# A change to a kernel

A Trainium2 kernel in Tile for eight cores. Each change is traced through the code before it is run; then its result is given, and at the end why.

## The inputs

From the reference program:

~~~python
kernel_name = 'mk_adj_resnorm_d4_adj_r2_82d9f9'
~~~

The reference program's inputs, by name, type and shape, before any split over the cores:

~~~text
x: bfloat16 [4096, 64]
adj: bfloat16 [4096, 4096]
L0_gnn_weight: bfloat16 [64, 64]
L0_gnn_bias: bfloat16 [64]
L1_gnn_W1: bfloat16 [64, 64]
L1_gnn_wih1: bfloat16 [192, 64]
L1_gnn_whh1: bfloat16 [192, 64]
L1_gnn_bih1: bfloat16 [192]
L1_gnn_bhh1: bfloat16 [192]
L1_gnn_W2: bfloat16 [64, 64]
L1_gnn_wih2: bfloat16 [192, 64]
L1_gnn_whh2: bfloat16 [192, 64]
L1_gnn_bih2: bfloat16 [192]
L1_gnn_bhh2: bfloat16 [192]
L2_gnn_W: bfloat16 [64, 64]
L3_gnn_W: bfloat16 [64, 128]
~~~

## The kernel

This version passes the check below.

~~~python
import ml_dtypes
import numpy as np
import concourse.bass as bass
import concourse.tile as tile
from concourse import mybir
DT = mybir.dt
ALU = mybir.AluOpType
AF = mybir.ActivationFunctionType
AX = mybir.AxisListType
ET = mybir.EngineType
NB = 8
CUT = 100.0
EPS = 1e-5
def input_shard_spec():
    return {"adj": (("core_a", "core_b", "hbm"), None)}
def kernel(tc, ins, outs):
    nc = tc.nc
    bf, f32, i16 = DT.bfloat16, DT.float32, DT.int16
    x, adj = ins["x"], ins["adj"]
    out = outs[0]
    pe = nc.tensor
    eye = np.eye(128, dtype=np.float32)
    tri = np.zeros((128, 128), dtype=np.float32)
    for p in range(128):
        tri[p, :p] = -128.0
    own = 128.0 * CUT * eye
    cen = np.kron(np.eye(2), np.eye(64) - 1.0 / 64.0).astype(np.float32)
    sel = np.zeros((128, 512), dtype=np.float32)
    for row, slot in ((0, 0), (1, 1), (2, 2), (3, 0), (4, 1), (5, 3)):
        sel[row, 128 * slot : 128 * slot + 128] = 1.0
    consts_np = np.concatenate(
        [tri + own, -128.0 - tri - own, eye, cen, sel], axis=1
    ).astype(ml_dtypes.bfloat16)
    consts_d = nc.inline_tensor(consts_np, name="consts_np")
    with (
        tc.sbuf_pool(name="big", bufs=1) as big,
        tc.sbuf_pool(name="l0", bufs=6) as l0,
        tc.sbuf_pool(name="l0m", bufs=8) as l0m,
        tc.sbuf_pool(name="lw", bufs=2) as lw,
        tc.psum_pool(name="ps", bufs=1) as psp,
    ):
        banks = [psp.tile([128, 512], f32, name=f"bank{i}") for i in range(8)]
        consts = big.tile([128, 1024], bf, name="consts")
        triw = consts[:, 0:128]
        lowu = consts[:, 128:256]
        ident = consts[:, 256:384]
        cenw = consts[:, 384:512]
        selw = consts[:, 512:1024]
        onesw = big.tile([128, 128], bf, name="onesw")
        nc.vector.memset(onesw[:], -128.0)
        nc.scalar.preload_act_table(AF.Abs_reciprocal_sqrt)
        xall = big.tile([128, NB, 4, 64], bf, name="xall")
        adjT = [big.tile([128, 4, 512], bf, name=f"adjT{a}") for a in range(NB)]
        sync_order = tc.manual_schedule(engines={ET.SP})
        sync_order.__enter__()
        nc.scalar.dma_start(out=consts[:, 0:256], in_=consts_d[:, 0:256])
        def load_adj(a, lo=0, hi=4):
            nc.sync.dma_start_transpose(
                out=adjT[a][:, lo:hi, :], in_=adj[:, 512 * a + 128 * lo : 512 * a + 128 * hi]
            )
        load_adj(7, 2, 4)
        load_adj(7, 0, 2)
        for a in (6, 5, 4, 3):
            load_adj(a)
        def load_x(lo):
            nc.sync.dma_start(
                out=xall[:, lo : lo + 4],
                in_=x[512 * lo : 512 * lo + 2048, :].rearrange("(a t p) f -> p a t f", a=4, p=128),
            )
        xown = big.tile([128, 4, 64], bf, name="xown")
        pid = nc.scalar.partition_id()
        zt = big.tile([128, 512], bf, name="zt")
        nc.vector.memset(zt[:], 0.0)
        ones32 = big.tile([128, 32], bf, name="ones32")
        nc.vector.memset(ones32[:], 1.0)
        epst = big.tile([128, 1], f32, name="epst")
        nc.vector.memset(epst[:], EPS)
        mhalf = big.tile([128, 1], f32, name="mhalf")
        nc.vector.memset(mhalf[:], -0.5)
        gath = [[big.tile([128, NB, 64], bf, name=f"gath{k}{t}")[:] for t in range(4)] for k in range(4)]
        gout = big.tile([128, NB, 256], bf, name="gout")
        def bd_load(name, n, src):
            t = big.tile([128, n, 128], bf, name=name)
            nc.gpsimd.memset(t[:], 0.0)
            for h in range(2):
                s = slice(64 * h, 64 * h + 64)
                nc.sync.dma_start(out=t[s, :, s], in_=src)
            return t
        load_x(4)
        load_adj(2)
        load_adj(1)
        load_x(0)
        load_adj(0)
        nc.sync.dma_start(out=consts[:, 256:1024], in_=consts_d[:, 256:1024])
        one = lambda w: w[:, :].unsqueeze(1)
        gru_in = []
        w0 = bd_load("w0", 1, one(ins["L0_gnn_weight"]))
        b0 = big.tile([128, 64], bf, name="b0")
        nc.sync.dma_start(
            out=b0[:], in_=ins["L0_gnn_bias"][:].rearrange("(o f) -> o f", o=1).to_broadcast([128, 64])
        )
        for k in (1, 2):
            wd = bd_load(f"W{k}", 1, one(ins[f"L1_gnn_W{k}"]))
            wih = bd_load(f"wih{k}", 3, ins[f"L1_gnn_wih{k}"][:, :].rearrange("(g o) f -> o g f", g=3))
            whh = bd_load(f"whh{k}", 3, ins[f"L1_gnn_whh{k}"][:, :].rearrange("(g o) f -> o g f", g=3))
            bt = big.tile([128, 2, 64], bf, name=f"bt{k}")
            nc.gpsimd.memset(bt[:], 0.0)
            for i, nm in ((0, "bih"), (3, "bhh")):
                nc.sync.dma_start(
                    out=bt[i : i + 3, :, :],
                    in_=ins[f"L1_gnn_{nm}{k}"][:].rearrange("(g f) -> g f", g=3).unsqueeze(1).to_broadcast([3, 2, 64]),
                )
            gru_in.append((wd, wih, whh, bt))
        pick_s = big.tile([128, 132], f32, name="pick_s")
        w2 = bd_load("w2", 1, one(ins["L2_gnn_W"]))
        w3 = bd_load("w3", 2, ins["L3_gnn_W"][:, :].rearrange("o (s f) -> o s f", s=2))
        sync_order.__exit__(None, None, None)
        def bview(i, n):
            return banks[i][:].bitcast(bf)[:, 0:n]
        def mm(o, lhsT, rhs, start, stop):
            pe.matmul(o, lhsT=lhsT, rhs=rhs, start=start, stop=stop, skip_group_check=True)
        def mm2(o, lhsT, rhs, start, stop):
            for h in range(2):
                half_cols = slice(64 * h, 64 * h + 64)
                mm(o[half_cols, :], lhsT[:, half_cols], rhs, start, stop)
        def tile_of(name, n):
            return big.tile([128, n], bf, name=name)
        w0c, w2c, w3c = (tile_of(n, w) for n, w in (("w0c", 128), ("w2c", 128), ("w3c", 256)))
        nc.gpsimd.memset(w0c[:], 0.0)
        nc.gpsimd.memset(w2c[:], 0.0)
        def center_w(dst, w, name):
            tot = big.tile([128, 1], f32, name=name)
            nc.vector.tensor_reduce(tot[:], w[:, 0, :], axis=AX.X, op=ALU.add)
            for h in range(2):
                s = slice(64 * h, 64 * h + 64)
                nc.vector.scalar_tensor_tensor(
                    dst[s, s], tot[s, :].to_broadcast([64, 64]), -1.0 / 64.0, w[s, 0, s], op0=ALU.mult, op1=ALU.add
                )
        def tposes(ps, srcs):
            for g, src in enumerate(srcs):
                pe.transpose(ps[:, 128 * g : 128 * g + 128], src, ident)
        gru = []
        for k in range(2):
            gru.append({n: tile_of(f"{n}{k}", w) for n, w in (("wihT", 384), ("wh", 384), ("WT", 128), ("wi", 384))})
            gru[k]["bt"] = gru_in[k][3]
        def g3(t):
            return [t[:, g, :] for g in range(3)]
        vl, M, S2, A1, W = {}, {}, {}, {}, {}
        agg0 = [banks[i][:, 0:128] for i in (5, 6)]
        CH = (0, 1, 2, 3)
        def mask(k, p=None):
            a = NB - 1 - k
            if k not in M:
                M[k] = l0m.tile([128, 4, 512], bf, name="m")
                S2[k] = l0.tile([128, 2, 512], bf, name="s2")
                W[k] = l0.tile([128, 4, 512], i16, name="w")
            sl = slice(0, 4) if p is None else slice(2 * p, 2 * p + 2)
            nc.vector.tensor_scalar(M[k][:, sl, :], adjT[a][:, sl, :], 0.0, None, op0=ALU.not_equal)
        def sums(k, p=None):
            m = M[k]
            pair = lambda q: nc.vector.tensor_tensor(S2[k][:, q, :], m[:, 2 * q, :], m[:, 2 * q + 1, :], op=ALU.add)
            if p is None and k > 3:
                nc.vector.tensor_tensor(S2[k][:], m[:, 0::2, :], m[:, 1::2, :], op=ALU.add)
            elif p != 0:
                pair(1)
                if p is None and k > 1:
                    pair(0)
            if p != 0:
                A1[k] = S2[k][:, 1, :]
                if k:
                    t = l0.tile([128, 512], bf, name="a1")
                    nc.vector.tensor_tensor(t[:], vl[k][:], S2[k][:, 1, :], op=ALU.add)
                    A1[k] = t[:]
            if p == 0 or (p is None and k == 1):
                pair(0)
            if p != 1 and k < NB - 1:
                vl[k + 1] = l0.tile([128, 512], bf, name="vl")
                nc.vector.tensor_tensor(vl[k + 1][:], A1[k], S2[k][:, 0, :], op=ALU.add)
        def relu(k, t, ch):
            nc.scalar.activation(W[k][:, t, :], ch, AF.Relu)
        def first(k, p):
            ch, t = banks[CH[(2 * k + 1 - p) % 4]][:], 2 * p + 1
            v = (vl[k][:] if k else None) if p else A1[k]
            if v is not None:
                mm2(ch, onesw[:], v, True, False)
            mm2(ch, triw, M[k][:, t, :], v is None, True)
            relu(k, t, ch)
        def second(k, p):
            ch, t = banks[CH[(2 * k + 1 - p) % 4]][:], 2 * p
            mm2(ch, lowu, M[k][:, t + 1, :], False, False)
            mm2(ch, triw, M[k][:, t, :], False, True)
            relu(k, t, ch)
        def agg(k):
            a = NB - 1 - k
            order = [(t, c) for t in (3, 2, 1, 0) for c in range(2)]
            if k == NB - 1:
                order.sort(key=lambda tc_: tc_[1])
            for t, c in order:
                for h in range(2):
                    lo = 256 * c + 128 * h
                    mm(
                        agg0[c][64 * h : 64 * h + 64, :], xall[:, a, t, :], W[k][:, t, lo : lo + 128].bitcast(bf),
                        k == 0 and t == 3, k == NB - 1 and t == 0,
                    )
        PN = [[4, 0], [2, 3]]
        def pn(c, h):
            return banks[PN[c][h]][:, 64 * c : 64 * c + 64]
        xb = big.tile([128, 4, 64], f32, name="xb")
        xsum = big.tile([128, 4], f32, name="xsum")
        xc = big.tile([128, 4, 64], bf, name="xc")
        def own_feat():
            center_w(w0c, w0, "w0sum")
            nc.vector.tensor_tensor(xb[:], xown[:], b0[:].unsqueeze(1).to_broadcast([128, 4, 64]), op=ALU.add)
            nc.vector.tensor_reduce(xsum[:], xb[:], axis=AX.X, op=ALU.add)
            nc.vector.scalar_tensor_tensor(
                xc[:], xsum[:].unsqueeze(2).to_broadcast([128, 4, 64]), -1.0 / 64.0, xb[:], op0=ALU.mult, op1=ALU.add
            )
        DPS, SCR = 7, 5
        tiles = [adjT[a][:, t, :] for a in reversed(range(NB)) for t in reversed(range(4))]
        psum, psumb = big.tile([128, 512], f32, name="psum"), big.tile([128, 512], bf, name="psumb")
        left = tiles[:8] + tiles[20:] + [psumb[:]]
        def fill(n):
            for _ in range(min(n, len(left))):
                start = len(left) == 21
                tile_ = left.pop(0)
                for g in range(4):
                    pe.matmul(
                        banks[DPS][32 * g : 32 * g + 32, 0:128], lhsT=ones32[:],
                        rhs=tile_[:, 128 * g : 128 * g + 128], start=start, stop=not left,
                        skip_group_check=True, tile_position=(0, 32 * g),
                    )
        def pool_sums():
            acc = tiles[8]
            for i in range(9, 20):
                o = psum if i < 19 else psumb
                nc.gpsimd.tensor_tensor(o[:], acc, tiles[i], op=ALU.add)
                acc = psum[:]
            nc.gpsimd.tensor_copy(pick_s[:, 0:4], ident[:, 0::32])
            nc.gpsimd.tensor_copy(pick_s[:, 4:], ident)
        pe_pool = tc.manual_schedule(engines={ET.PE, ET.Pool})
        pe_pool.__enter__()
        pool_sums()
        with tc.manual_schedule(engines={ET.Activation, ET.DVE}):
            def warm(n):
                for _ in range(n):
                    mm(banks[6][:], zt[:, 0:128], zt[:], True, True)
            warm(6)
            mask(0, 1)
            sums(0, 1)
            mask(0, 0)
            sums(0, 0)
            first(0, 1)
            first(0, 0)
            second(0, 1)
            nc.scalar.dma_start(
                out=xown[:], in_=x[bass.ds(pid * 512, 512), :].rearrange("(t p) f -> p t f", t=4)
            )
            mask(1, 1)
            mask(1, 0)
            sums(1)
            fill(4)
            for k in range(1, NB):
                first(k, 1)
                second(k - 1, 0)
                if k == 1:
                    fill(4)
                if k + 1 < NB:
                    if k < 3:
                        mask(k + 1, 1)
                        mask(k + 1, 0)
                    else:
                        mask(k + 1)
                    sums(k + 1)
                first(k, 0)
                second(k, 1)
                if k == 4:
                    for q in range(3):
                        agg(q)
                elif k > 4:
                    agg(k - 2)
            own_feat()
            second(7, 0)
            agg(6)
            for h in range(2):
                mm2(pn(0, h), ident, xc[:, h, :], True, False)
            agg(7)
            for h in range(2):
                mm2(pn(1, h), ident, xc[:, 2 + h, :], True, False)
        TF, GT, AG = (4, 6), (2, 3), (0, 1)
        cs = [slice(0, 128), slice(128, 256)]
        late_order = tc.manual_schedule(engines={ET.Activation, ET.DVE})
        late_order.__enter__()
        with tc.collective(
            replica_groups=[list(range(8))],
            shared_outs=[g for gg in gath for g in gg] + [gout[:]],
            sems=19,
        ) as cc:
            def pn_mm(c, lhsT, w, start, stop):
                for h in range(2):
                    mm2(pn(c, h), lhsT, w[:, 64 * h : 64 * h + 64], start, stop)
            def tf(c, i=0):
                return banks[TF[c]][:, 256 + 128 * i : 384 + 128 * i]
            def gt(c, i):
                return banks[GT[c]][:, 128 * i : 128 * i + 128]
            def ag(c):
                return banks[AG[c]][:, 0:128]
            def node(name):
                return big.tile([128, 2, 128], bf, name=name)
            def feat(name):
                return big.tile([128, 256], bf, name=name)
            def tmp(name, c, dt=bf):
                return lw.tile([128, 128], dt, name=f"{name}{c}")
            def half(o, h):
                return o[:, 64 * h : 64 * h + 64]
            def square(c, h, st):
                sq = lw.tile([128, 64], bf, name=f"sq{c}{h}")
                nc.scalar.activation(sq[:], pn(c, h), AF.Square, scale=0.125, accum_out=st[:, h : h + 1])
            def rsqrt(rs, st):
                nc.scalar.activation(rs, st, AF.Abs_reciprocal_sqrt, bias=epst[:])
            def send(k, t, payload):
                cc.remote_dma_broadcast_einops(
                    gath[k][t], payload, remote_sem=cc.sems[4 * k + t], repeat="R p f -> S p R f"
                )
            def norm_send(k, c, o):
                st, var, six, rs = (
                    lw.tile([128, n], f32, name=f"{nm}{c}") for nm, n in (("st", 1), ("var", 2), ("six", 6), ("rs", 2))
                )
                nc.vector.bn_stats(six[:], pn(c, 1))
                nc.vector.bn_aggr(var[:], six[:])
                square(c, 0, st)
                rsqrt(rs[:, 0:1], st[:])
                nc.vector.tensor_scalar(half(o, 0), pn(c, 0), rs[:, 0:1], None, op0=ALU.mult)
                send(k, 2 * c, half(o, 0))
                rsqrt(rs[:, 1:2], var[:, 1:2])
                nc.scalar.activation(half(o, 1), pn(c, 1), AF.Identity, scale=rs[:, 1:2])
                send(k, 2 * c + 1, half(o, 1))
            def recv(k, ts=range(4)):
                for t in ts:
                    cc.wait_inc(cc.sems[4 * k + t], 16, acquire=[gath[k][t]])
            def spmm(k, t, c, start=False, stop=False, blocks=range(NB)):
                for a in blocks:
                    for h in range(2):
                        lo = 256 * c + (h if k == 3 else 128 * h)
                        nodes = slice(lo, 256 * c + 256, 2) if k == 3 else slice(lo, lo + 128)
                        mm(
                            ag(c)[64 * h : 64 * h + 64, :], gath[k][t][:, a, :], adjT[a][:, t, nodes],
                            start and a == 0, stop and a == NB - 1,
                        )
            def to_feat(c, pairs):
                for i, (src, dst) in enumerate(pairs):
                    mm2(tf(c, i), src[:, c, :], ident, True, True)
                    (nc.vector.tensor_copy if c else nc.scalar.copy)(dst[:, cs[c]], tf(c, i))
            scale0 = float(2.0 ** (127 - CUT))
            agg0s = feat("agg0s")
            nc.vector.tensor_scalar_mul(agg0s[:, cs[0]], agg0[0], scale0)
            nc.scalar.mul(agg0s[:, cs[1]], agg0[1], scale0)
            x1, x1T = node("x1"), feat("x1T")
            for c in range(2):
                pn_mm(c, agg0s[:, cs[c]], w0c[:], False, True)
                norm_send(0, c, x1[:, c, :])
            PN[:] = [[4, 6], [4, 6]]
            recv(0)
            nc.scalar.preload_act_table(AF.Sigmoid)
            def prep(k):
                wd, wih, whh, _ = gru_in[k]
                tposes(bview(SCR, 896), g3(whh) + [wd[:, 0, :]] + g3(wih))
            def prep_copies(k):
                g = gru[k]
                nc.vector.tensor_copy(g["WT"][:], bview(SCR, 512)[:, 384:512])
                nc.vector.tensor_copy(g["wihT"][:], bview(SCR, 896)[:, 512:896])
                nc.vector.tensor_copy(g["wh"][:], bview(SCR, 384))
            def prep_wi(k):
                mm2(banks[SCR][:, 0:384], gru[k]["WT"][:], gru[k]["wihT"][:], True, True)
                nc.scalar.copy(gru[k]["wi"][:], banks[SCR][:, 0:384])
            prep(0)
            prep_copies(0)
            def gn(c, i):
                return banks[AG[c]][:, 128 + 128 * i : 256 + 128 * i]
            def biases(k, c, parts=(0, 1)):
                bias = gru[k]["bt"][:].rearrange("o h f -> o (h f)")
                if 0 in parts:
                    mm2(banks[GT[c]][:, 0:256], bias, selw[:, 0:256], True, False)
                if 1 in parts:
                    mm2(banks[AG[c]][:, 128:384], bias, selw[:, 256:512], True, False)
            def gru_pre(k, c, hT):
                g = gru[k]
                for o, j in ((gt(c, 0), 0), (gt(c, 1), 1), (gn(c, 1), 2)):
                    mm2(o, g["wh"][:, 128 * j : 128 * j + 128], hT[:, cs[c]], False, j == 2)
            def gate_mm(k, c, j, ags):
                o = (gt(c, 0), gt(c, 1), gn(c, 0))[j]
                mm2(o, gru[k]["wi"][:, 128 * j : 128 * j + 128], ags[:], False, True)
            def gru_layer(k, hT, work):
                ags, r, z, omz, t1, t2, zx, n, t3 = (
                    [tmp(nm, c, dt) for c in range(2)]
                    for nm, dt in (
                        ("ags", bf), ("r", f32), ("z", bf), ("omz", bf), ("t1", f32), ("t2", f32), ("zx", bf),
                        ("n", bf), ("t3", bf),
                    )
                )
                def gates(c, between=None):
                    gate_mm(k, c, 0, ags[c])
                    if between:
                        between()
                    gate_mm(k, c, 1, ags[c])
                    gate_mm(k, c, 2, ags[c])
                    nc.scalar.activation(r[c][:], gt(c, 0), AF.Sigmoid)
                    nc.scalar.activation(z[c][:], gt(c, 1), AF.Sigmoid)
                    nc.scalar.activation(omz[c][:], gt(c, 1), AF.Sigmoid, scale=-1.0)
                def mul1(c):
                    nc.vector.tensor_tensor(t1[c][:], r[c][:], gn(c, 1), op=ALU.mult)
                def add2(c):
                    nc.vector.tensor_tensor(t2[c][:], t1[c][:], gn(c, 0), op=ALU.add)
                    nc.scalar.activation(n[c][:], t2[c][:], AF.Tanh)
                def mulz(c):
                    (nc.vector if c else nc.gpsimd).tensor_tensor(zx[c][:], z[c][:], hT[:, cs[c]], op=ALU.mult)
                def mul3(c):
                    nc.vector.tensor_tensor(t3[c][:], omz[c][:], n[c][:], op=ALU.mult)
                if k == 0:
                    spmm(k, 0, 0)
                spmm(k, 1, 0)
                work(0)
                spmm(k, 0, 1)
                work(1)
                gru_pre(k, 0, hT)
                spmm(k, 2, 0)
                gru_pre(k, 1, hT)
                work("b")
                spmm(k, 3, 0, stop=True)
                nc.vector.tensor_copy(ags[0][:], ag(0))
                spmm(k, 1, 1)
                gates(0)
                mulz(0)
                spmm(k, 2, 1)
                spmm(k, 3, 1, stop=True)
                mul1(0)
                add2(0)
                nc.vector.tensor_copy(ags[1][:], ag(1))
                work("c")
                mul3(0)
                if k == 0:
                    pn_mm(0, zx[0][:], ident, True, False)
                gates(1, (lambda: pn_mm(0, t3[0][:], ident, False, True)) if k == 0 else None)
                work("d")
                yield t3[0], zx[0], lambda: mul1(1), lambda: add2(1)
                mulz(1)
                work("e")
                work("f")
                mul3(1)
                if k == 0:
                    pn_mm(1, zx[1][:], ident, True, False)
                    pn_mm(1, t3[1][:], ident, False, True)
                    spmm(1, 0, 0, blocks=range(2, NB))
                yield t3[1], zx[1], None, None
            def work_a(i):
                if i in (0, 1):
                    biases(0, i, (0,))
                    to_feat(i, [(x1, x1T)])
                elif i == "b":
                    prep_wi(0)
                elif i == "d":
                    prep(1)
                elif i == "e":
                    for c in range(2):
                        biases(1, c)
                    recv(1, (0,))
                    spmm(1, 0, 0, blocks=range(2))
                    mm2(banks[DPS][:, 128:512], gru[1]["WT"][:], gru[1]["wihT"][:], True, True)
            fill(13)
            for c in range(2):
                biases(0, c, (1,))
            h1, h1T = node("h1"), feat("h1T")
            for c, (_, _, more1, more2) in enumerate(gru_layer(0, x1T, work_a)):
                for h in range(2):
                    nc.vector.tensor_scalar(half(h1[:, c, :], h), pn(c, h), 0.0, None, op0=ALU.max)
                    send(1, 2 * c + h, half(h1[:, c, :], h))
                if c == 0:
                    nc.scalar.copy(gru[1]["WT"][:], bview(SCR, 512)[:, 384:512])
                    more1()
                    more2()
                    nc.vector.tensor_copy(gru[1]["wihT"][:], bview(SCR, 896)[:, 512:896])
            recv(1, (1, 2, 3))
            nc.vector.tensor_copy(gru[1]["wh"][:], bview(SCR, 384))
            degs = big.tile([128, 128], f32, name="degs")
            deg, dcl, dsq, dnode, rdn = (
                big.tile([128, 4], f32, name=n) for n in ("deg", "dcl", "dsq", "dnode", "rdn")
            )
            dnb, rdb = (big.tile([128, 4, 64], f32, name=n) for n in ("dnb", "rdb"))
            rdeg, dinv = (big.tile([128, 256], f32, name=n) for n in ("rdeg", "dinv"))
            nc.vector.tensor_copy(degs[:], banks[DPS][:, 0:128])
            center_w(w2c, w2, "w2sum")
            def spread(bank, b, step):
                for c in range(2):
                    for g in range(2):
                        for h in range(2):
                            lo = 256 + 128 * c + 64 * g
                            if step == 1:
                                src, nodes = b[:, 2 * c + h, :], slice(4 + 64 * g, 68 + 64 * g)
                            else:
                                src, nodes = b[:, 2 * c + g, :], slice(4 + h, 132, 2)
                            mm(banks[bank][64 * h : 64 * h + 64, lo : lo + 64], src, pick_s[:, nodes], True, True)
            def work_b(i):
                if i in (0, 1):
                    to_feat(i, [(h1, h1T)])
                elif i == "b":
                    nc.scalar.copy(gru[1]["wi"][:], banks[DPS][:, 128:512])
                elif i == "c":
                    mm(banks[DPS][:, 0:4], degs[:], pick_s[:, 0:4], True, True)
                elif i == "f":
                    scale2(0, rsp, (0,))
                elif i == "e":
                    nc.vector.tensor_copy(dnb[:], dnode[:].unsqueeze(2).to_broadcast([128, 4, 64]))
                    spread(DPS, dnb, 1)
                elif i == "d":
                    for c in range(2):
                        pn_mm(c, x1T[:, cs[c]], cenw, c == 0, False)
            def idle2(n):
                for _ in range(n):
                    mm2(banks[GT[0]][:], zt[:, 0:128], zt[:], True, True)
            x2, y2 = node("x2"), node("y2")
            def tf2(c, j, n=1):
                return banks[GT[c]][:, 256 + 128 * j : 256 + 128 * (j + n)]
            def turn2(c, j):
                mm2(tf2(c, j), (y2, x2)[j][:, c, :], ident, True, True)
            rsp = big.tile([128, 2], f32, name="rsp")
            def scale2(c, rs, hs=(0, 1)):
                for h in hs:
                    t = 2 * c + h
                    nc.vector.scalar_tensor_tensor(
                        half(y2[:, c, :], h), pn(c, h), rs[:, h : h + 1],
                        dnode[:, t : t + 1].to_broadcast([128, 64]), op0=ALU.mult, op1=ALU.mult,
                    )
                    send(2, t, half(y2[:, c, :], h))
            def own2(c, rs):
                for h in range(2):
                    nc.vector.tensor_scalar(half(x2[:, c, :], h), pn(c, h), rs[:, h : h + 1], None, op0=ALU.mult)
            for c, (t3, zx, more1, more2) in enumerate(gru_layer(1, h1T, work_b)):
                hp, hr = tmp("hp", c), tmp("hr", c)
                if c:
                    nc.scalar.preload_act_table(AF.Abs_reciprocal_sqrt)
                else:
                    nc.vector.tensor_scalar(dcl[:], banks[DPS][:, 0:4], 1.0, 1e-35, op0=ALU.add, op1=ALU.max)
                    nc.gpsimd.tensor_tensor(dsq[:], dcl[:], mhalf[:].to_broadcast([128, 4]), op=ALU.pow)
                nc.vector.tensor_tensor(hp[:], t3[:], zx[:], op=ALU.add)
                if c:
                    scale2(0, rsp, (1,))
                if c == 0:
                    nc.vector.tensor_scalar(deg[:], banks[DPS][:, 0:4], 1.0, None, op0=ALU.add)
                nc.vector.tensor_scalar(hr[:], hp[:], 0.0, None, op0=ALU.max)
                pn_mm(c, hr[:], cenw, False, True)
                if c == 0:
                    idle2(2)
                    for i in range(2):
                        mm2(banks[GT[1]][:, 128 * i : 128 * i + 128], w3[:, i, :], cenw, True, True)
                    idle2(2)
                    more1()
                    six, var = lw.tile([128, 2, 6], f32, name="six"), lw.tile([128, 2, 2], f32, name="var")
                    for h in range(2):
                        nc.vector.bn_stats(six[:, h, :], pn(0, h))
                    for h in range(2):
                        nc.vector.bn_aggr(var[:, h, :], six[:, h, :])
                    ve = lw.tile([128, 2], f32, name="ve")
                    for h in range(2):
                        nc.vector.tensor_scalar(ve[:, h : h + 1], var[:, h, 1:2], EPS, None, op0=ALU.add)
                    for h in range(2):
                        nc.gpsimd.tensor_tensor(rsp[:, h : h + 1], ve[:, h : h + 1], mhalf[:], op=ALU.pow)
                    more2()
                    nc.vector.scalar_tensor_tensor(dnode[:], deg[:], 0.0, dsq[:], op0=ALU.is_gt, op1=ALU.mult)
            st, var, six, rs = (
                lw.tile([128, n], f32, name=nm) for nm, n in (("st2", 1), ("var2", 2), ("six2", 6), ("rs2", 2))
            )
            nc.vector.bn_stats(six[:], pn(1, 1))
            nc.vector.bn_aggr(var[:], six[:])
            square(1, 0, st)
            rsqrt(rs[:, 0:1], st[:])
            rsqrt(rs[:, 1:2], var[:, 1:2])
            scale2(1, rs)
            own2(0, rsp)
            own2(1, rs)
            nc.vector.tensor_copy(dinv[:], banks[DPS][:, 256:512])
            nc.vector.reciprocal(rdn[:], deg[:])
            nc.vector.tensor_copy(rdb[:], rdn[:].unsqueeze(2).to_broadcast([128, 4, 64]))
            xyT = [big.tile([128, 2, 128], bf, name=f"xyT{c}") for c in range(2)]
            recv(2)
            def tail(k, scale, hook, post, late=lambda c: None):
                a = [tmp("ags", c) for c in range(2)]
                spmm(k, 0, 0, True)
                spmm(k, 1, 0)
                hook(0)
                spmm(k, 0, 1, True)
                hook(1)
                spmm(k, 2, 0)
                hook(2)
                spmm(k, 3, 0, stop=True)
                nc.vector.tensor_tensor(a[0][:], ag(0), scale[:, cs[0]], op=ALU.mult)
                spmm(k, 1, 1)
                hook(3)
                post(0, a[0])
                spmm(k, 2, 1)
                spmm(k, 3, 1, stop=True)
                nc.vector.tensor_tensor(a[1][:], ag(1), scale[:, cs[1]], op=ALU.mult)
                late(0)
                if k == 2:
                    spread(SCR, rdb, 2)
                else:
                    mm2(banks[AG[0]][:], zt[:, 0:128], zt[:], True, True)
                post(1, a[1])
                late(1)
            def own_mm(c):
                mm2(ag(c), ident, xyT[c][:, 0, :], False, False)
                pn_mm(c, xyT[c][:, 1, :], cenw, c == 0, False)
            def pre2(i):
                if i == 0:
                    turn2(0, 0)
                    nc.scalar.copy(xyT[0][:, 0, :], tf2(0, 0))
                elif i == 1:
                    turn2(0, 1)
                    nc.scalar.copy(xyT[0][:, 1, :], tf2(0, 1))
                elif i == 2:
                    turn2(1, 0)
                    turn2(1, 1)
                    nc.vector.tensor_copy(xyT[1][:].rearrange("p i n -> p (i n)"), tf2(1, 0, 2))
                    own_mm(0)
                elif i == 3:
                    own_mm(1)
            x3, x3T = node("x3"), feat("x3T")
            def post2(c, a):
                pn_mm(c, a[:], w2c[:], False, True)
                norm_send(3, c, x3[:, c, :])
            tail(2, dinv, pre2, post2)
            recv(3)
            def rows(c, u):
                bank = ((4, 2, 6, 6), (5, 3, 7, 7))[c][u]
                lo = 64 if u == 3 else 0
                return banks[bank][64 * c : 64 * c + 64, lo : lo + 64]
            def rows4(c, feats, w, start, stop):
                for u in (2, 3, 0, 1):
                    mm(rows(c, u), feats[:, u // 2 :: 2], half(w, u % 2), start and u != 3, stop)
            def pre3(i):
                if i < 2:
                    for g in range(2):
                        for h in range(2):
                            mm(
                                tf(i)[64 * h : 64 * h + 64, 64 * g : 64 * g + 64], half(x3[:, i, :], g),
                                ident[:, h::2], True, True,
                            )
                    (nc.vector.tensor_copy if i else nc.scalar.copy)(x3T[:, cs[i]], tf(i))
                elif i == 2:
                    nc.scalar.copy(rdeg[:], banks[SCR][:, 256:512])
                    for c in range(2):
                        rows4(c, x3T[:, cs[c]], w3c[:, 0:128], True, False)
            x4 = big.tile([128, 256], bf, name="x4")
            st4 = big.tile([128, 4, 2], f32, name="st4")
            six4 = big.tile([128, 2, 6], f32, name="six4")
            rs4 = big.tile([128, 4], f32, name="rs4")
            sq4 = big.tile([128, 64], bf, name="sq4")
            def post3(c, a):
                rows4(c, a[:], w3c[:, 128:256], False, True)
                q = slice(64 * c, 64 * c + 64)
                for h in range(2):
                    nc.scalar.activation(
                        sq4[q, :], rows(c, h), AF.Square, scale=0.125, accum_out=st4[q, h, 1:2]
                    )
                    nc.vector.bn_stats(six4[q, h, :], rows(c, 2 + h))
                for h in range(2):
                    nc.vector.bn_aggr(st4[q, 2 + h, :], six4[q, h, :])
                for h in range(2):
                    u = slice(2 * h, 2 * h + 2)
                    nc.scalar.activation(rs4[q, u], st4[q, u, 1], AF.Abs_reciprocal_sqrt, bias=epst[q, :])
                nc.scalar.activation(x4[q, 0:64], rows(c, 0), AF.Identity, scale=rs4[q, 0:1])
            def send3(c):
                q = slice(64 * c, 64 * c + 64)
                nc.vector.tensor_scalar(x4[q, 64:128], rows(c, 1), rs4[q, 1:2], None, op0=ALU.mult)
                nc.vector.tensor_tensor(
                    x4[q, 128:256].rearrange("p (h f) -> p h f", h=2),
                    banks[(6, 7)[c]][q, 0:128].rearrange("p (h f) -> p h f", h=2),
                    rs4[q, 2:4].unsqueeze(2).to_broadcast([64, 2, 64]), op=ALU.mult,
                )
                for t in range(1 + c):
                    b = out_part(c, t)
                    cc.remote_dma_broadcast_einops(
                        gout[b, :, :], x4[b, :], remote_sem=cc.sems[16 + c + t], repeat="R p f -> S p R f"
                    )
            def out_part(c, t):
                return slice(64 + 32 * t, 96 + 32 * t) if c else slice(0, 64)
            nc.vector.tensor_tensor(w3c[:, 0:128], banks[GT[1]][:, 0:128], cenw, op=ALU.add)
            nc.vector.tensor_copy(w3c[:, 128:256], banks[GT[1]][:, 128:256])
            tail(3, rdeg, pre3, post3, send3)
            outv = out[:, :].rearrange("(a p t) f -> p a (t f)", a=NB, p=128)
            for c, t in ((0, 0), (1, 0), (1, 1)):
                b = out_part(c, t)
                cc.wait_inc(cc.sems[16 + c + t], 16, acquire=[gout[b, :, :]])
                nc.sync.dma_start(out=outv[b], in_=gout[b, :, :])
        late_order.__exit__(None, None, None)
        pe_pool.__exit__(None, None, None)
~~~

## The check

Each version is built for the chip and then run in the instruction-level simulator with its race detector on. The run must end, and the outputs must be finite and agree with the reference within bounds. A version can fail by a data race, a semaphore race, a deadlock, NaN or inf, wrong values, a read of memory that it has not written, or a refusal by the build. The simulator fills memory that was never written with NaN and refuses most reads of bytes that still belong to an earlier tile. Tile gives a tile its slot at its first write; tiles of one tag take their slots in the order in which the code first writes them, while other ready work may be reordered; a deadlock over slots is found when the kernel is built.

## Change 1, to the kernel above

~~~diff
--- before.py
+++ after.py
@@ -154,7 +154,10 @@
                 M[k] = l0m.tile([128, 4, 512], bf, name="m")
                 S2[k] = l0.tile([128, 2, 512], bf, name="s2")
                 W[k] = l0.tile([128, 4, 512], i16, name="w")
-            sl = slice(0, 4) if p is None else slice(2 * p, 2 * p + 2)
+            on_pool = 0 < k < 4
+            sl = slice(on_pool if not p else 2, 2 if p == 0 else 4)
+            if on_pool and not p:
+                nc.gpsimd.tensor_scalar(M[k][:, 0, :], adjT[a][:, 0, :], 0.0, None, op0=ALU.not_equal)
             nc.vector.tensor_scalar(M[k][:, sl, :], adjT[a][:, sl, :], 0.0, None, op0=ALU.not_equal)
         def sums(k, p=None):
             m = M[k]
@@ -239,7 +242,6 @@
             nc.gpsimd.tensor_copy(pick_s[:, 4:], ident)
         pe_pool = tc.manual_schedule(engines={ET.PE, ET.Pool})
         pe_pool.__enter__()
-        pool_sums()
         with tc.manual_schedule(engines={ET.Activation, ET.DVE}):
             def warm(n):
                 for _ in range(n):
@@ -252,9 +254,6 @@
             first(0, 1)
             first(0, 0)
             second(0, 1)
-            nc.scalar.dma_start(
-                out=xown[:], in_=x[bass.ds(pid * 512, 512), :].rearrange("(t p) f -> p t f", t=4)
-            )
             mask(1, 1)
             mask(1, 0)
             sums(1)
@@ -274,10 +273,15 @@
                 first(k, 0)
                 second(k, 1)
                 if k == 4:
+                    pool_sums()
                     for q in range(3):
                         agg(q)
                 elif k > 4:
                     agg(k - 2)
+                if k == 5:
+                    nc.scalar.dma_start(
+                        out=xown[:], in_=x[bass.ds(pid * 512, 512), :].rearrange("(t p) f -> p t f", t=4)
+                    )
             own_feat()
             second(7, 0)
             agg(6)
~~~

### Trace

1. The diff, in order.
 - Hunk 1, `mask`: for k = 1, 2, 3 slot 0 of `M[k]` (tag "m", pool `l0m`) moves to a Pool `tensor_scalar`. The DVE slice start becomes `on_pool` or 2, and the end 2 or 4.
 - Hunk 2: `pool_sums()` leaves the head of the PE/Pool ordered region. It touches `psum`, `psumb` and `pick_s`.
 - Hunk 3: the `xown` DMA on the ACT queue leaves its place before `mask(1, 1)`.
 - Hunk 4: `pool_sums()` is called at k == 4 before the `agg` calls, and the `xown` DMA is issued at the end of trip k == 5.

2. Does every call of `mask` still cover all four slots?
 - k = 0: `mask(0, 1)` gives slice(2, 4). `mask(0, 0)` gives slice(False, 2), slots 0 and 1.
 - k = 1: `mask(1, 1)` gives slots 2 and 3. `mask(1, 0)` puts slot 0 on Pool and slice(True, 2), slot 1, on DVE.
 - k = 2 and 3: these come from loop trips k = 1 and 2, where `if k < 3` holds, so they take the same split form.
 - k = 4 to 7: `mask(k + 1)` has p None, `on_pool` False, and slice(False, 4), all slots.
 - For p None with `on_pool` True the start would be 1 and Pool would take slot 0, which is also complete, but no call does this.
 Every slot is written exactly once.

3. Are bool bounds accepted? A Python bool is an int with value 0 or 1, so `slice(True, 2)` indexes as 1:2. The DVE operand for k = 1 is [128, 1, 512] on both sides, so the shapes match.

4. Is the Pool instruction legal? Its input `adjT[a][:, 0, :]` and output `M[k][:, 0, :]` are both SBUF bf16 [128, 512]. The Trainium skill's page on PSUM forbids GpSimd only PSUM operands, and none appears here. The scalar is an immediate 0.0, and the compare yields 1.0 or 0.0 as on DVE. The Trainium skill does not list a compare as refused on GpSimd, so a small risk about the builder remains. Values are exact for an inequality against zero.

5. Who orders the two writers of `M[k]` and its readers? The writes touch different bytes: slot 0 is bytes 0 to 1023 of each partition's tile, slot 1 is 1024 to 2047. The readers of slot 0 are `pair(0)` in `sums` on DVE and `mm2(ch, triw, M[k][:, t, :], False, True)` in `second(k, 0)` with t = 0 on PE. Both are traced after the Pool write, since `sums(1)` follows `mask(1, 0)` and `second(1, 0)` comes in trip k = 2. Dependencies come from tile access history across engines, so each gets a wait on Pool. For k = 2, `sums(2)` runs `pair(1)`, then `pair(0)`, then `A1`; only `pair(0)` waits. No read is unordered.

6. Do the slots of tag "m" change? `l0m` has 8 buffers and there are 8 masks, so none is reused. The first write of `M[1]` is still the DVE write in `mask(1, 1)`. Tags "w", "s2", "vl" and "a1" keep their order of first writes. `W[6]` takes `W[0]`'s slot at `first(6, 1)` in trip k = 6, and `agg(0)` is traced at trip 4. PE order there is unchanged because `pool_sums` adds nothing to PE.

7. Can Pool and DVE wait on each other in a ring?
 - Pool, ordered part: three slot-0 masks (adjT[6], adjT[5], adjT[4]), then eleven adds and two copies.
 - The masks wait only for transposing loads on SP. Those loads (6, 5, 4, 3) stand before any `bd_load` DMA in `sync_order`, so they do not depend on a Pool memset.
 - `pool_sums` needs `ident`, loaded by the `consts[:, 256:1024]` DMA, also before `w0`'s DMAs.
 - Even with a memset of `bd_load` behind the masks in Pool order, SP has issued these loads already.
 DVE waits for Pool, Pool waits only for SP, and the needed part of SP waits for neither. There is no ring.

8. Is `psumb` written before `fill` reads it? `left` holds 8 + 12 + 1 = 21 entries. `fill(4)` before the loop and `fill(4)` at k = 1 take entries 0 to 7, `tiles[0..7]`. `fill(13)` takes 12 tiles and `psumb`, after `recv(0)`. `pool_sums` is traced at k == 4, so the read sees a writer and waits. The start test at length 21 and stop on an empty list are untouched.

9. Are the sums themselves the same? `pool_sums` reads `tiles[8]` to `tiles[19]`, i.e. adjT[5], adjT[4], adjT[3], which nothing overwrites. The running add writes `psum` from `psum` over equal element positions, and core k keeps its own 16 partitions; the read-after-write is a tracked dependency anyway. For i = 19 the result goes to `psumb`. `pick_s` is first read in `work_b("c")`, long after.

10. Does the Pool tail hold up something later? The next Pool compute is `mulz(0)` in `gru_layer(0)`, whose inputs come later; being behind twelve moves costs time only.

11. The `xown` DMA: `pid` comes from the ACT partition id before the region, on the same engine that issues the DMA. Its only reader is `own_feat()` on DVE, called after the k = 7 trip, so the write at k = 5 is traced first. ACT holds the DMA between relus, and it waits for no data. It is a plain copy on ACT beside SP transposes; the Trainium skill's DMA page says a transpose next to ordinary DMAs needs nothing.

12. DVE neighbours: the changed operands start at partition 0 as before, so no quadrant mismatch arises. Pool and DVE may contend for the shared SBUF ports, which the Trainium skill's SBUF page describes as blocking, not corruption. No tile is added, so space is unchanged.

13. Weighing: the riskiest new access is the Pool write to `M[k][:, 0, :]` read by DVE `pair(0)` and PE; it is traced before both readers and closed by the tracked tile dependency. The remaining doubt is acceptance of `not_equal` on Pool. The forecast is that the version passes.

Verdict before the run: it passes the check (chance of passing: 88 in 100).

### Result

The version was refused by the build.

~~~text
AssertionError: tensor_scalar on nc.gpsimd: op0=not_equal and op1=bypass must each be one of bypass, add, subtract, mult, max, min, is_equal, is_gt, is_ge, is_le, is_lt, the Pool engine's TENSOR_SCALAR op set (neuron-cc: NCC_IXCG966 "Instruction engine check failed (Pool)"; a bit-vector op pair is a Vector-engine-only form there, NCC_IBIR766). not_equal and the bit-vector ops run on nc.vector.tensor_scalar; divide, pow, mod and abs_max on neither engine's tensor_scalar
~~~

## Trying a fix

Steps 4 and 13 left this open as a doubt, whether Pool accepts `not_equal`, and step 4 judged the risk small. The message settles it: `op0=not_equal` is outside the Pool op set, while `op1=bypass` is in it. The line is the new `nc.gpsimd.tensor_scalar`, reached for k = 1, 2 and 3.

~~~diff
--- before.py
+++ after.py
@@ -158,5 +158,7 @@
             sl = slice(on_pool if not p else 2, 2 if p == 0 else 4)
             if on_pool and not p:
-                nc.gpsimd.tensor_scalar(M[k][:, 0, :], adjT[a][:, 0, :], 0.0, None, op0=ALU.not_equal)
+                nc.gpsimd.tensor_scalar(
+                    M[k][:, 0, :], adjT[a][:, 0, :], 0.0, 0.0, op0=ALU.is_equal, op1=ALU.is_equal
+                )
             nc.vector.tensor_scalar(M[k][:, sl, :], adjT[a][:, sl, :], 0.0, None, op0=ALU.not_equal)
         def sums(k, p=None):
~~~

Both ops are now in the printed Pool set. The first `is_equal` gives 1.0 for a zero entry and 0.0 otherwise; the second compares that with 0.0 and inverts it, so slot 0 holds what `not_equal` gave, for negative entries too. Bytes, readers and instruction count stay the same. The remaining risk is a refusal of two chained compares, or a fault in the moved sums or the moved `xown` load that the refusal hid; both look small. Chance of passing: 89 in 100.

The patched version passed the check.

The run confirms that the build takes two chained `is_equal` on Pool and that the check passes; the patched version was not run on a chip. The patch cures the fault and gives up nothing of the change: slot 0 of `M[1]` to `M[3]` stays on Pool, in the same one instruction each. The moved `pool_sums()` and `xown` DMA passed along with it, but no run tested either hunk alone.

## Why change 1 failed

The rule comes from the message: an op that `nc.vector.tensor_scalar` takes may lie outside the set that `tensor_scalar` on `nc.gpsimd` takes, and legal memory, dtype and shape do not change that. Before the change the compare stood only on `nc.vector`, and that engine choice kept it legal. Comparing with 0.0 twice is the same inequality built from an allowed op, so the mask values are unchanged.

On a chip. The build refuses this version, so no program exists and nothing reaches a chip.

The trace in hindsight. Step 4 went wrong. It checked memory and operands and closed the question of the op with "a small risk about the builder remains", giving little weight to the chance that a compare legal on DVE is refused on Pool.

No line printed before the run gives Pool's op list. What was visible is that the only `not_equal` in the passing kernel goes to `nc.vector`, while its Pool arithmetic is only `tensor_tensor` with add, mult and pow, never a `tensor_scalar`. The moved instruction was a form and op with no precedent on that engine, and deserved far more weight than a chance of passing of 88 left it.

Step 13 named the ordering of the slot 0 write as the riskiest access, with op acceptance only as remaining doubt. Steps 5, 7, 8 and 11, on ordering, the ring, `psumb` and `xown`, agree with the pass of the patched version, since the patch changes only the ops and the second scalar of the Pool write, not its tensor operands or its place. Step 10 miscounts: `pool_sums` has eleven adds and two copies, as step 7 says, so thirteen instructions and not twelve; the refusal does not turn on it.

To carry over. When a change moves a `tensor_scalar` from `nc.vector` to `nc.gpsimd`, check `op0` and `op1` against Pool's own op set, which has is_equal but not not_equal. Legal memory, dtype and shape do not settle it.
